# A change to a kernel

A Trainium2 kernel in raw Bass. Each change is traced through the code before it is run; then its result is given, and at the end why.

## The inputs

From the reference program:

~~~python
kernel_name = 'mk_macaron_d2_jaxref_r8_43f048'
~~~

The reference program's inputs, by name, type and shape:

~~~text
L0_attn_x: float32 [4, 512, 256]
L0_attn_Wq: float32 [256, 256]
L0_attn_bq: float32 [256]
L0_attn_Bq: float32 [16, 256]
L0_attn_Aq: float32 [256, 16]
L0_attn_Wk: float32 [256, 256]
L0_attn_bk: float32 [256]
L0_attn_Bk: float32 [16, 256]
L0_attn_Ak: float32 [256, 16]
L0_attn_Wv: float32 [256, 256]
L0_attn_bv: float32 [256]
L0_attn_Bv: float32 [16, 256]
L0_attn_Av: float32 [256, 16]
L0_attn_Wo: float32 [256, 256]
L0_attn_bo: float32 [256]
L0_attn_Bo: float32 [16, 256]
L0_attn_Ao: float32 [256, 16]
L0_ffn_W_base: float32 [256, 256]
L0_ffn_b_base: float32 [256]
L0_ffn_W_router: float32 [8, 256]
L0_ffn_A_w: float32 [8, 8, 256]
L0_ffn_B_w: float32 [8, 256, 8]
L1_attn_wq_down: float32 [256, 96]
L1_attn_q_norm_w: float32 [96]
L1_attn_wq_up: float32 [96, 2048]
L1_attn_wq_rope: float32 [96, 1024]
L1_attn_wkv_down: float32 [256, 64]
L1_attn_kv_norm_w: float32 [64]
L1_attn_wkv_up: float32 [64, 4096]
L1_attn_wk_rope: float32 [256, 64]
L1_attn_wo: float32 [2048, 256]
L1_ffn_gate_weight: float32 [32, 128, 256]
L1_ffn_up_weight: float32 [32, 128, 256]
L1_ffn_down_weight: float32 [32, 256, 128]
L1_ffn_topk_idx: int32 [2048, 4]
L1_ffn_topk_weight: float32 [2048, 4]
~~~

## The kernel

This version passes the check below. Parts that the changes do not touch are left out, as marked.

~~~python
from contextlib import ExitStack
import numpy as np
import concourse.bass as bass
from concourse import mybir
F32 = mybir.dt.float32
BF16 = mybir.dt.bfloat16
I32 = mybir.dt.int32
U32 = mybir.dt.uint32
ALU = mybir.AluOpType
ACT = mybir.ActivationFunctionType
AX = mybir.AxisListType.X
ds = bass.ds
P = 128
B, L, D = 4, 512, 256
TILES = B * L // P
TPB = L // P
KD = D // P
class Link:
    def __init__(self, eng, sem, tick=None):
        self.eng, self.sem, self.base, self.n, self.tick = eng, sem, 0, 0, tick
# ... lines 21 to 33 left out
    for _ in range(3):
        link(dve.scalar_tensor_tensor(out=t, in0=y, scalar=-0.5, in1=y, op0=ALU.mult, op1=ALU.mult))
        link(dve.tensor_tensor(t, t, v, ALU.mult))
        link(dve.scalar_tensor_tensor(out=y, in0=t, scalar=1.5, in1=y, op0=ALU.add, op1=ALU.mult))
def row_scales(dve, link, r):
    for t in range(TILES):
        ins = dve.bn_aggr(r.mv[:, 2 * t:2 * t + 2], r.stats[:, 6 * t:6 * t + 6])
    link(ins)
    var = r.mv[:, :].rearrange("p (j c) -> p j c", c=2)[:, :, 1]
    link(dve.tensor_scalar(r.var[:, :], var, 1e-5, None, ALU.add))
    inverse_root(dve, link, r.var[:, :], r.rstd[:, :], r.tmp[:, :])
def layernorm(dve, r, b, xn, xn_ready):
    normal_rows(dve, r.x, b, r.mv, r.rstd, b * TPB, xn, xn_ready)
def row_stats(dve, r, b):
    for j in range(TPB):
        t = b * TPB + j
        ins = dve.bn_stats(r.stats[:, ds(6 * t, 6)], r.x[:, ds(t * D, D)])
    return ins
class Rows:
    def __init__(self, ctx, nc):
        def sb(n, cols):
            return ctx.enter_context(nc.sbuf_tensor(n, [P, cols], F32))
        self.x, self.stats, self.mv = sb("x", TILES * D), sb("x_stats", 6 * TILES), sb("x_mv", 2 * TILES)
        self.var, self.rstd, self.tmp = sb("x_var", TILES), sb("x_rstd", TILES), sb("x_tmp", TILES)
NE, TOPK, INTER = 32, 4, 128
NC = TILES * TOPK
NBLK = 96
assert NBLK >= B * L * TOPK // P + NE - 1
class Scales:
    def __init__(self, ctx, nc, tag, cols):
        def sb(n, w):
            return ctx.enter_context(nc.sbuf_tensor(f"{tag}_{n}", [P, w], F32))
        self.mv, self.var, self.rstd, self.tmp = sb("mv", 2 * cols), sb("var", cols), sb("rstd", cols), sb("tmp", cols)
def batch_scales(dve, link, r, b, sc):
    for j in range(TPB):
        t = b * TPB + j
        ins = dve.bn_aggr(sc.mv[:, 2 * j:2 * j + 2], r.stats[:, 6 * t:6 * t + 6])
    link(ins)
    var = sc.mv[:, :].rearrange("p (j c) -> p j c", c=2)[:, :, 1]
    link(dve.tensor_scalar(sc.var[:, :], var, 1e-5, None, ALU.add))
    inverse_root(dve, link, sc.var[:, :], sc.rstd[:, :], sc.tmp[:, :])
def normal_rows(dve, x, b, mv, rstd, first, out, ready):
    for j in range(TPB):
        t = b * TPB + j
        dve.tensor_scalar(out[:, j * D:(j + 1) * D], x[:, t * D:(t + 1) * D], mv[:, 2 * (first + j):2 * (first + j) + 1],
                          rstd[:, first + j:first + j + 1], ALU.subtract, ALU.mult).then_inc(ready, 1)
def split3(pool, step, src, rest, hi, mid, lo, done):
# ... lines 81 to 83 left out
    pool.tensor_tensor(lo, rest, mid, ALU.subtract).then_inc(done, 1)
def scatter(pool, c, slot, rows_dram, row, done):
    pool.indirect_dma_start(out=rows_dram, out_offset=bass.IndirectOffsetOnAxis(ap=slot[:, c:c + 1], axis=0),
                            in_=row, in_offset=None).then_inc(done, 16)
# ... lines 88 to 94 stand in the diff
    iota8, NREST = iota[:, 0:E], len(rest_loads(None, None))
    NT = len(Q_PART) * HD
    KC = NT + 3
    SLOT = H * L
# ... lines 99 to 101 left out
    F1, F2 = 7, 25
    QSC, QLN, QT, QK, QV = 0, 1, 2, 3, 7
# ... lines 104 to 127 left out
        for step, js in ((2, (0, 1)), (3, (2,)), (4, (3,))):
# ... lines 129 to 143 left out
    with ExitStack() as ctx:
        def sb(n, shape, dt=F32):
            return ctx.enter_context(nc.sbuf_tensor(f"a0_{n}", shape, dt))
        def ps(n, cols=512):
            return ctx.enter_context(nc.psum_tensor(f"a0_{n}", [P, cols], F32))
        def sem(n):
            return ctx.enter_context(nc.semaphore(f"a0_{n}"))
        QS = ring[:, 0:SLOT].bitcast(BF16)
        KS = ring[:, SLOT:2 * SLOT].bitcast(BF16)
        W, CHUNKS = NE * NC, NE * NC // 512
        free = 2 * SLOT
        def scratch(cols, dt=F32):
            nonlocal free
            t = ring[:, free:free + (cols if dt != BF16 else cols // 2)]
# ... lines 158 to 170 stand in the diff
        gap, ex, den, g1, g2 = (sb(n, [P, 4]) for n in ("gap", "ex", "den", "g1", "g2"))
        oh, G = sb("oh", [P, 32]), sb("G", [P, 32])
        hid, hidT = sb("hid", [P, TPB * E * R]), sb("hidT", [E * R + 1, L])
        xn, xT, xd = sb("xn", [P, TPB * D]), sb("xT", [P, KD * L]), sb("xd", [P, TPB * D])
        qf, rest, part = sb("qf", [P, 2 * L]), sb("rest", [P, L]), sb("part", [P, 2 * 3 * L], BF16)
        V = sb("V", [P, 3 * TPB * H * 32])
        Pr = sb("P", [P, 2 * HPG * L])
# ... lines 178 to 184 stand in the diff
        (dstep, pstep, ptick, u_ready, u_free, s_ready, exp_done, pv_done, o_copied, t_ready, t_free, w_ready) = (sem(n) for n in (
            "dstep", "pstep", "ptick", "u_ready", "u_free", "s_ready", "exp_done", "pv_done", "o_copied", "t_ready",
            "t_free", "w_ready"))
        w_free = [sem(f"w_free{i}") for i in range(2)]
        (fn_ready, main_read, h_copied, gap_ready, ex_ready, h_gated, an_ready, xd_ready, o_read, biased, qf_ready, part_ready,
         nm_ready, mpart_ready, ones_set, pads_in, max_in, hid_ones) = (sem(n) for n in (
             "fn_ready", "main_read", "h_copied", "gap_ready", "ex_ready", "h_gated", "an_ready", "xd_ready", "o_read",
# ... lines 192 to 200 stand in the diff
        def turned(eng, key):
            eng.wait_ge(t_ready, t_index[key] + 1)
# ... lines 203 to 212 left out
        def _(pe):
# ... lines 214 to 225 left out
            def side(i, p):
# ... lines 227 to 250 left out
                for key in main_units(i, p):
# ... lines 252 to 254 left out
                    if kind == "m":
                        _, n, b, j = key
# ... lines 257 to 260 left out
                    elif kind == "l":
                        _, n, b, c = key
                        emptied(pe, ("h", n, b))
                        for j in range(2):
                            ins = pe.matmul(out[:, j * D:(j + 1) * D], hidT[:, (2 * c + j) * P:(2 * c + j + 1) * P],
                                            wlora[0:65, 0:D], start=True, stop=True)
                    elif kind == "qk":
# ... lines 268 to 274 stand in the diff
                    else:
# ... lines 276 to 282 stand in the diff
                                ins = pe.matmul(out[:, j * D:(j + 1) * D], xT[:, o:o + P], w(k, 2 if kind == "v" else 3, 0, D),
                                                start=(k == 0), stop=(k == KD - 1))
# ... lines 285 to 303 left out
            def values(st):
# ... lines 305 to 311 left out
                pe.wait_ge(exp_done, 4 * st + 4)
                for c in range(HPG):
                    o = ((g // 4 % 3) * TPB + kt) * H + (g % 4) * HPG + c
                    ins = pe.matmul(psO[32 * c:32 * c + 32, :], V[:, o * 32:(o + 1) * 32],
                                    Pr[:, ((kt % 2) * 4 + c) * L:((kt % 2) * 4 + c + 1) * L],
# ... lines 317 to 340 stand in the diff
                for n in (2 * (p % 2), 2 * (p % 2) + 1):
# ... lines 342 to 346 left out
                    values(4 * (g - 2) + kt - 1)
# ... lines 348 to 360 stand in the diff
                for t in range(3):
                    act.dma_start(QS[NT + t:NT + t + 1, o:o + HPG * L], mpart[:, t * P:(t + 1) * P]).then_inc(max_in, 16)
            def side(i, p):
# ... lines 364 to 366 left out
                for key in turn_units(i, p):
                    kind = key[0]
# ... lines 369 to 386 left out
                for key in main_units(i, p):
# ... lines 388 to 392 left out
                    elif kind == "qk":
# ... lines 394 to 398 left out
                        act.activation(qf[:, (c % 2) * L:(c % 2 + 1) * L], bank(key)[:, :], ACT.Identity,
                                       bias=bias_qk[:, n:n + 1], scale=1.0 if c % 2 else HD ** -0.5).then_inc(free_of(key), 1)
                        released(act, key)
                        act.sem_inc(qf_ready, 1)
                    elif kind == "v":
                        _, b, u = key
# ... lines 405 to 410 left out
                        act.copy(V[:, o:o + 2 * H * 32].rearrange("p (j c) -> p j c", c=32)[:, :, 0:HD],
                                 bank(key)[:, :].rearrange("p (j c) -> p j c", c=HD)).then_inc(free_of(key), 1)
                if ffn_at(i, p, 5):
                    k = chain(*ffn_at(i, p, 5))
# ... lines 415 to 425 stand in the diff
                    if live(g - 2):
                        st = 4 * (g - 2) + kt
                        act.wait_ge(s_ready, 4 * st + c + 1)
                        if st >= 2 and c == 0:
                            act.wait_ge(pv_done, st - 1)
                        o = ((kt % 2) * 4 + c) * L
                        act.activation(Pr[:, o:o + L], psS[c % 2][:, :], ACT.Exp).then_inc(exp_done, 1)
# ... lines 433 to 439 left out
        def _(dve):
# ... lines 441 to 470 left out
            def normalise(g):
# ... lines 472 to 476 left out
                ao = AO[:, :].rearrange("p (t f) -> p t f", t=TPB)[:, :, a:a + HPG * HD]
                dve.tensor_tensor(ao.rearrange("p t (a d) -> p t a d", d=HD), o[:, :, :, 0:HD],
                                  rc.unsqueeze(3).to_broadcast([P, TPB, HPG, HD]), ALU.mult).then_inc(t_free, 1)
# ... lines 480 to 494 stand in the diff
                link(dve.tensor_copy(start[:, 1:NE], ec(run)[:, 0:NE - 1, NC - 1]))
                link(dve.tensor_tensor(cnt, ec(run)[:, :, NC - 1], start, ALU.subtract))
                link(dve.tensor_scalar(cnti, cnt, float(P - 1), None, ALU.add))
                link(dve.tensor_scalar(cnti, cnti, 7, None, ALU.logical_shift_right))
                link(dve.tensor_copy(nbf, cnti))
                link(dve.tensor_tensor_scan(bend, one[:, 0:1].to_broadcast([P, NE]), nbf, 0.0, ALU.mult, ALU.add))
                link(dve.tensor_tensor(off, bend, nbf, ALU.subtract))
                dve.scalar_tensor_tensor(out=off, in0=off, scalar=float(P), in1=start, op0=ALU.mult,
                                         op1=ALU.subtract).then_inc(based, 1)
                link(dve.tensor_scalar(past, bend, iota[:, NBLK:NBLK + 1], None, ALU.is_le))
                link(dve.tensor_reduce(owners, past, AX, ALU.add))
                dve.tensor_scalar(owner, owners, float(NE - 1), None, ALU.min).then_inc(owned, 1)
# ... lines 507 to 514 left out
            def add(key, b, u):
                produced(dve, key)
                xj = x[:, (b * TPB + 2 * u) * D:(b * TPB + 2 * u + 2) * D]
                return dve.tensor_tensor(xj, bank(key)[:, :], xj, ALU.add).then_inc(free_of(key), 1)
            def side(i, p):
                g = 4 * i + p // 8
# ... lines 521 to 537 stand in the diff
                        turned(dve, (("x", 1, 3, 1), ("q", 3, KD - 1), ("x", 2, 1, 1), ("x", 2, 2, 1))[b])
# ... lines 539 to 565 left out
                if ffn_at(i, p, 12) and ffn_at(i, p, 12)[0] == 2:
                    b = ffn_at(i, p, 12)[1]
                    if b >= 1:
                        dve.wait_ge(placed[(b - 1) % 2], 16 * TPB * TOPK * ((b - 1) // 2 + 1))
# ... lines 570 to 578 stand in the diff
                if 0 <= b < B:
# ... lines 580 to 582 left out
                    if p == OST:
                        for u in range(2):
                            released(dve, ("p", b, u))
                        link(row_stats(dve, r, b))
                    if p == OSC:
                        batch_scales(dve, link, r, b, s2)
# ... lines 589 to 599 stand in the diff
                    if live(g):
# ... lines 601 to 607 left out
        @block.gpsimd
        def _(pool):
            step = Link(pool, pstep, ptick)
# ... lines 611 to 637 stand in the diff
                    xj = x[:, (b * TPB + j) * D:(b * TPB + j + 1) * D]
                    pool.tensor_tensor(xj, xj, bias_o, ALU.add).then_inc(biased, 1)
                pool.wait_ge(biased, TPB * (b + 1))
# ... lines 641 to 656 left out
            def rows(b, lo, hi):
                if b == 0 and lo == 0:
                    pool.wait_ge(rows_clear, 16 * 12)
                for n in range(lo, hi):
                    j = n // TOPK
# ... lines 662 to 689 stand in the diff
                         part[0:3, 0:L].unsqueeze(1).to_broadcast([3, n, L])).then_inc(pads_in, 16)
            def clear(lo, hi):
                w = zero.shape[1]
                rows = rows_dram.rearrange("(p j) d -> p (j d)", p=P)
                for n in range(lo, hi):
                    sp.dma_start(rows[:, n * w:(n + 1) * w], zero).then_inc(rows_clear, 16)
            for i in range(-2, B + 2):
# ... lines 697 to 714 left out
                if i in (0, 1):
                    if i == 0:
                        sp.wait_ge(owned, 1)
                        sp.dma_start(block_expert[0:1, :], owner[0:NBLK, 0:1]).then_inc(owner_in, 16)
                        sp.wait_ge(zeroed, 1)
                    clear(6 * i, 6 * i + 6)
# ... lines 721 to 740 stand in the diff
            return ctx.enter_context(nc.sbuf_tensor(f"{tag}_{n}", shape, dt))
        def ps(n):
            return [ctx.enter_context(nc.psum_tensor(f"{tag}_{n}{i}", [P, 512], F32)) for i in range(2)]
        def sem(n):
# ... lines 745 to 758 stand in the diff
        def _(sp):
            def load(g):
                if g >= NX:
                    sp.wait_ge(turned, GRP * (g - NX + 1))
                o = (g % NX) * GRP * D
# ... lines 764 to 797 stand in the diff
                if b < NBLK:
                    act.wait_ge(turned, b + 1)
                    if b >= 2:
                        act.wait_ge(gu_done, b - 1)
                    act.copy(xgT[:, (b % 2) * D:(b % 2 + 1) * D], psX[b % 2][:, 0:D]).then_inc(xT_ready, 1)
                m = b - 1
                if 0 <= m < NBLK:
                    act.wait_ge(gu_done, m + 1)
                    if m >= 2:
                        act.wait_ge(hm_ready, m - 1)
                    act.activation(sg[:, (m % 2) * P:(m % 2 + 1) * P], psG[m % 2][:, 0:P], ACT.Silu).then_inc(sg_ready, 1)
# ... lines 809 to 817 stand in the diff
                    act.wait_ge(made, h + 1)
                    o = h * P + (DR if h % 2 == 0 else 0)
                    act.copy(la.qw[:, o:o + KVR], (psX + psG)[h % 4][0:QR, 0:KVR]).then_inc(kept, 1)
                for c in range(PAIRS):
                    act.wait_ge(made, H1 + c + 1)
                    act.copy(la.vo[:, c * D:(c + 1) * D], (psX + psG)[c % 4][:, 0:D]).then_inc(kept, 1)
                act.copy(la.identb[:, :], ident[:, :])
                act.copy(la.mask[:, :], la.maskf[:, :])
        @block.vector
        def _(dve):
            for b in range(NBLK + 1):
                if b < NBLK:
                    dve.wait_ge(sg_ready, b + 1)
                    if b >= 2:
                        dve.wait_ge(h_turned, b - 1)
                    dve.tensor_tensor(hm[:, (b % 2) * P:(b % 2 + 1) * P], psG[b % 2][:, P:2 * P],
                                      sg[:, (b % 2) * P:(b % 2 + 1) * P], ALU.mult).then_inc(hm_ready, 1)
                m = b - 1
                if 0 <= m:
                    dve.wait_ge(h_turned, m + 1)
                    if m >= 2:
                        dve.wait_ge(y_done, m - 1)
# ... lines 840 to 854 stand in the diff
            expert = {}
            for b in range(-1, NBLK + 2):
                m = b + 1
                if m < NBLK:
                    g = m // GRP
                    if m % GRP == 0:
                        pe.wait_ge(block_in[g % NX], 16 * (g // NX + 1))
# ... lines 862 to 908 left out
H1, DN, DR, DV, QR, KVR = 16, 128, 64, 128, 96, 64
ND = QR + KVR + DR
PAIRS = H1 // 2
class Latent:
    def __init__(self, ctx, nc):
        def sb(n, shape, dt=F32):
            return ctx.enter_context(nc.sbuf_tensor(f"la_{n}", shape, dt))
# ... lines 916 to 920 left out
        self.maskf, self.mask, self.identb = sb("maskf", [P, P]), sb("mask", [P, P], BF16), sb("identb", [P, P], BF16)
# ... lines 922 to 925 left out
        self.loads, self.loaded = latent_loads(self, a, self.qup, self.kup, self.vup, self.wo), loaded
def latent_stage(nc, r, ident, la, slot, rows_dram, placed):
    AT = {3: 0, 2: 512, 0: 896, 1: 1024}
    BANKS = ((3,), (2, 0), (1,))
# ... lines 930 to 936 left out
    with ExitStack() as ctx:
        def sb(n, shape, dt=F32):
            return ctx.enter_context(nc.sbuf_tensor(f"a1_{n}", shape, dt))
        def sem(n):
            return ctx.enter_context(nc.semaphore(f"a1_{n}"))
# ... lines 942 to 948 stand in the diff
        nb, sums, rec = ([sb(f"{n}{i}", [P, 4]) for i in range(2)] for n in ("nb", "sums", "rec"))
        pr, prT = [sb(f"pr{i}", [P, NS]) for i in range(2)], [sb(f"prT{i}", [P, NS]) for i in range(2)]
        xd, mv, var, rstd, tmp = sb("xd", [P, TPB * D]), sb("mv", [P, 8]), sb("var", [P, 4]), sb("rstd", [P, 4]), sb("tmp", [P, 4])
        psA = ctx.enter_context(nc.psum_tensor("a1_psA", [P, 1536], F32))
        psP = ctx.enter_context(nc.psum_tensor("a1_psP", [P, 1536], F32))
        psU = ctx.enter_context(nc.psum_tensor("a1_psU", [P, 512], F32))
        psO = ctx.enter_context(nc.psum_tensor("a1_psO", [P, 512], F32))
# ... lines 956 to 960 left out
        block = ctx.enter_context(nc.Block())
# ... lines 962 to 1234 left out
    cT, one = scale * np.concatenate([c, c], 1).T, np.full((DR, L), scale, f)
# ... lines 1236 to 1256 left out
def ffn_layout(a):
    g = lambda n: np.asarray(a["L0_ffn_" + n])
    E, R = g("A_w").shape[0:2]
# ... lines 1260 to 1269 left out
def moe_layout(a):
# ... lines 1271 to 1273 left out
    cols = lambda t: t.reshape(TILES, P, TOPK).transpose(1, 0, 2).reshape(P, NC)
    return {"mo_w": np.concatenate([gu, g("down_weight").transpose(2, 0, 1).reshape(INTER, -1)], 1),
            "mo_idx": cols(g("topk_idx")), "mo_weight": cols(g("topk_weight"))}
# ... lines 1277 to 1286 stand in the diff
            return ctx.enter_context(nc.sbuf_tensor(n, shape, dt))
        def sem(n):
# ... lines 1289 to 1298 stand in the diff
        early, middle, late = [load(4), load(5)], [load(0), load(2)], [load(1), load(3)]
        tiles_of = lambda lo, hi: (r.x[:, lo * TPB * D:hi * TPB * D].rearrange("p (t d) -> p t d", d=D),
                                   a["x"].rearrange("b (t p) d -> p (b t) d", p=P)[:, lo * TPB:hi * TPB, :])
        xv = out.rearrange("b (t p) d -> p (b t) d", p=P)
        with ExitStack() as c:
            fs = lambda n, shape, dt=F32: c.enter_context(nc.sbuf_tensor(n, shape, dt))
            wmain, wlora = fs("wmain", [P, a["ff_main"].shape[1]]), fs("wlora", [65, D])
            aw = fs("aw", [P, a["at_w"].shape[1]])
# ... lines 1307 to 1334 stand in the diff
    host = {"x": np.asarray(inputs["L0_attn_x"]), **ffn_layout(inputs), **attention_layout(inputs), **moe_layout(inputs),
            **latent_layout(inputs), **constants()}
# ... lines 1337 to 1345 left out
~~~

## The check

Each version is built for the chip and then run in the instruction-level simulator with its race detector on. The run must end, and the outputs must be finite and agree with the reference within bounds. A version can fail by a data race, a semaphore race, a deadlock, NaN or inf, wrong values, a read of memory that it has not written, or a refusal by the build. The simulator fills memory that was never written with NaN and refuses most reads of bytes that still belong to an earlier tile.

## Change 1, to the kernel above

~~~diff
--- before.py
+++ after.py
@@ -88,7 +88,8 @@
 H, HD, HPG = 16, 16, 4
 GROUPS = B * H // HPG
 def first_layer(nc, r, ident, ring, wt, wmain, wlora, iota, bias_qk, bias_v, bias_o, part_dram, slot, rows_dram,
-                placed, early, middle, late, experts_in, weight, block_expert, first_loads, route_loads, rest_loads):
+                placed, early, middle, late, experts_in, weight, block_expert, dest, dest_in, table_dram, spare, first_loads,
+                route_loads, row_loads, rest_loads):
     E, R = 8, 8
     NM = D + E + E * R
     Q_PART, K_PART = (0, 0, 1, 1, 0, 2), (0, 1, 0, 1, 2, 0)
@@ -158,13 +159,15 @@
             free += cols if dt != BF16 else cols // 2
             return t if dt == F32 else t.bitcast(dt)
         counts, cums, run, hot = scratch(W), scratch(W), scratch(W), scratch(W, BF16)
-        upb, oneb, one, idxf0 = scratch(P, BF16), scratch(P, BF16), scratch(1), scratch(NC)
+        lessb, oneb, one, idxf0 = scratch(P, BF16), scratch(P, BF16), scratch(1), scratch(NC)
+        lowi, highi = scratch(NC, I32), scratch(NC, I32)
         start, cnt, nbf, bend, off = (scratch(NE) for _ in range(5))
         cnti, past, owners, owner = scratch(NE, I32), scratch(NE), scratch(1), scratch(1, I32)
         assert free <= 3 * SLOT
-        zero = run
+        zero, place = run, dest[:, 0:NC]
         lora_b, lora_a = ring[0:16, 0:4 * D], ring[0:16, 4 * D:8 * D]
         upper, idx = ring[:, 8 * D:8 * D + P], ring[:, 8 * D + P:8 * D + P + NC].bitcast(I32)
+        number = sb("number", [P, NC], I32)
         ec = lambda t: t.rearrange("p (e c) -> p e c", c=NC)
         fxT = sb("fxT", [P, TPB * D])
         top, topi, idxf = sb("top", [P, 32]), sb("topi", [P, 32], U32), sb("idxf", [P, 32])
@@ -178,7 +181,7 @@
         mx = [sb(f"mx{i}", [P, 16]) for i in range(2)]
         nm, nrest, mpart = sb("nm", [16, P]), sb("nrest", [16, P]), sb("mpart", [16, 3 * P], BF16)
         Osb, AO, rec = sb("Osb", [P, L]), sb("AO", [P, TPB * D]), sb("rec", [P, 16])
-        sa, s2, sd, sf = (Scales(ctx, nc, f"a0_s{n}", TPB) for n in ("a", "2", "d", "f"))
+        sa, s2, sd = (Scales(ctx, nc, f"a0_s{n}", TPB) for n in ("a", "2", "d"))
         AOT, fxn = xT, xn
         psU, psS, psW = ([ps(f"ps{n}{i}") for i in range(2)] for n in "USW")
         psO, psT = ps("psO"), ps("psT")
@@ -192,9 +195,10 @@
              "biased", "qf_ready", "part_ready", "nm_ready", "mpart_ready", "ones_set", "pads_in", "max_in", "hid_ones"))
         part_saved, terms_in = ([sem(f"{n}{i}") for i in range(2)] for n in ("part_saved", "terms_in"))
         (first_in, route_in, rest_in, v_padded, hot_ready, counted, drained, scanned, based, absorbed, kept, zeroed,
-         rows_clear, owned, owner_in, merged, counts_read) = (sem(n) for n in ("first_in", "route_in", "rest_in", "v_padded", "hot_ready", "counted", "drained",
+         rows_clear, owned, owner_in, rows_in, slots_ready, place_ready, table_clear, entered) = (sem(n) for n in ("first_in", "route_in", "rest_in", "v_padded", "hot_ready", "counted", "drained",
                                          "scanned", "based", "absorbed", "kept", "zeroed", "rows_clear",
-                                         "owned", "owner_in", "merged", "counts_read"))
+                                         "owned", "owner_in", "rows_in", "slots_ready", "place_ready",
+                                         "table_clear", "entered"))
         ABSORB = [(k, c) for c in range(4) for k in range(KD)]
         ab_bank = lambda n: (psU + psS)[n % 4][:, 0:D]
         block = ctx.enter_context(nc.Block())
@@ -268,7 +272,7 @@
                         _, b, c = key
                         emptied(pe, ("q", b, KD - 1))
                         if b == 0 and c == 0:
-                            pe.wait_ge(merged, 4)
+                            pe.wait_ge(kept, 4)
                         for k in range(KD):
                             ins = pe.matmul(out[:, :], w(k, c % 2, (c // 2) * P, (c // 2 + 1) * P), xT[:, k * L:(k + 1) * L],
                                             start=(k == 0), stop=(k == KD - 1))
@@ -276,7 +280,7 @@
                         _, b, u = key
                         emptied(pe, ("q" if kind == "v" else "ao", b, KD - 1))
                         if kind == "v" and b == 0 and u == 0:
-                            pe.wait_ge(merged, 8)
+                            pe.wait_ge(kept, 8)
                         for j in range(2):
                             for k in range(KD):
                                 o = k * L + (2 * u + j) * P
@@ -317,24 +321,33 @@
                                     start=(kt == 0), stop=(kt == TPB - 1), tile_position=(0, 32 * c),
                                     skip_group_check=True)
                 ins.then_inc(pv_done, 1)
-            def absorb():
-                pe.wait_ge(rest_in, 16 * NREST)
-                for n, (k, c) in enumerate(ABSORB):
+            def count():
+                pe.wait_ge(hot_ready, 1)
+                for q in range(CHUNKS):
+                    c = slice(q * 512, (q + 1) * 512)
+                    if q >= 2:
+                        pe.wait_ge(drained, q - 1)
+                    pe.matmul(psU[q % 2][:, :], oneb, hot[:, c], start=True, stop=True)
+                    pe.matmul(psS[q % 2][:, :], lessb, hot[:, c], start=True, stop=True).then_inc(counted, 1)
+            def absorb(lo, hi):
+                if lo == 0:
+                    pe.wait_ge(rest_in, 16 * NREST)
+                    pe.wait_ge(drained, CHUNKS)
+                for n in range(lo, hi):
+                    k, c = ABSORB[n]
                     if n >= 4:
                         pe.wait_ge(kept, n - 3)
                     pe.matmul(ab_bank(n), lora_b[:, c * D + k * P:c * D + (k + 1) * P], lora_a[:, c * D:(c + 1) * D],
                               start=True, stop=True).then_inc(absorbed, 1)
-            pe.wait_ge(hot_ready, 1)
-            for q in range(CHUNKS):
-                c = slice(q * 512, (q + 1) * 512)
-                pe.matmul((psU + psS)[q][:, :], oneb, hot[:, c], start=True, stop=True)
-                pe.matmul((psW + [psO, psT])[q][:, :], upb, hot[:, c], start=True, stop=True).then_inc(counted, 1)
             pe.wait_ge(first_in, 16 * len(first_loads))
-            pe.wait_ge(drained, CHUNKS)
             pe.wait_ge(hid_ones, 1)
             for i, p in points:
                 if i == -2 and p == F1 + 5:
-                    absorb()
+                    count()
+                if i == -2 and p == F1 + 9:
+                    absorb(0, 4)
+                if i == -1 and p == QK + 2:
+                    absorb(4, 8)
                 if i == 0 and p == 0:
                     pe.wait_ge(kept, 8)
                 g, kt = 4 * i + p // 8, p // 2 % 4
@@ -348,13 +361,8 @@
                 side(i, p)
         @block.scalar
         def _(act):
-            for dst, src in route_loads(idx, upper):
+            for dst, src in route_loads(idx, upper, number[:, :]):
                 act.dma_start(dst, src).then_inc(route_in, 16)
-            for q in range(CHUNKS):
-                act.wait_ge(counted, q + 1)
-                c = slice(q * 512, (q + 1) * 512)
-                act.copy(counts[:, c], (psU + psS)[q][:, :])
-                act.copy(cums[:, c], (psW + [psO, psT])[q][:, :]).then_inc(drained, 1)
             def max_rows(g):
                 act.wait_ge(mpart_ready, g + 1)
                 o = (g // 4 % 2) * SLOT + (g % 4) * HPG * L
@@ -415,11 +423,11 @@
                     act.wait_ge(gap_ready, k + 1)
                     act.activation(ex[:, :], gap[:, :], ACT.Exp).then_inc(ex_ready, 1)
                 if i == -2 and p == F1 + 5:
-                    act.wait_ge(scanned, 1)
-                    act.wait_ge(counts_read, 1)
-                    for n in range(len(ABSORB)):
-                        act.wait_ge(absorbed, n + 1)
-                        act.mul(counts[:, n * D:(n + 1) * D], ab_bank(n), 0.5).then_inc(kept, 1)
+                    for q in range(CHUNKS):
+                        act.wait_ge(counted, q + 1)
+                        c = slice(q * 512, (q + 1) * 512)
+                        act.copy(counts[:, c], psU[q % 2][:, :])
+                        act.copy(cums[:, c], psS[q % 2][:, :]).then_inc(drained, 1)
             for i, p in points:
                 g, kt = 4 * i + p // 8, p // 2 % 4
                 for c in (2 * (p % 2), 2 * (p % 2) + 1):
@@ -480,15 +488,36 @@
             def first_rows(b):
                 if b == 0:
                     dve.wait_ge(first_in, 16 * len(first_loads))
-                link(row_stats(dve, r, b))
-                batch_scales(dve, link, r, b, sf)
-                if b >= 1:
+                    link(row_stats(dve, r, b))
+                    batch_scales(dve, link, r, b, sa)
+                    normal_rows(dve, x, b, sa.mv, sa.rstd, 0, fxn, fn_ready)
+                else:
                     turned(dve, ("q", b - 1, KD - 1))
-                normal_rows(dve, x, b, sf.mv, sf.rstd, 0, fxn, fn_ready)
+                    normal_rows(dve, x, b, r.mv, r.rstd, b * TPB, fxn, fn_ready)
+            def one_hot():
+                dve.wait_ge(route_in, 16 * 4)
+                link(dve.tensor_copy(idxf0, idx))
+                dve.tensor_scalar(lessb, upper, -1.0, None, ALU.add)
+                dve.tensor_tensor(ec(hot), idxf0.unsqueeze(1).to_broadcast([P, NE, NC]),
+                                  iota[:, 0:NE].unsqueeze(2).to_broadcast([P, NE, NC]), ALU.is_equal).then_inc(hot_ready, 1)
+            def absorb(lo, hi):
+                if lo == 0:
+                    dve.wait_ge(rest_in, 16 * NREST)
+                    dve.tensor_scalar(bias_qk[:, 0:KD], bias_qk[:, 0:KD], HD ** -0.5, None, ALU.mult)
+                for n in range(lo, hi):
+                    k, c = ABSORB[n]
+                    dve.wait_ge(absorbed, n + 1)
+                    w = wt[:, (k * 4 + c) * D:(k * 4 + c + 1) * D]
+                    dve.scalar_tensor_tensor(out=w, in0=ab_bank(n), scalar=0.5, in1=w, op0=ALU.mult, op1=ALU.add).then_inc(kept, 1)
+            def places():
+                dve.wait_ge(slots_ready, 1)
+                dve.tensor_scalar(lowi, slot[:, :], P - 1, None, ALU.bitwise_and)
+                link(dve.tensor_scalar(highi, slot[:, :], 7, None, ALU.logical_shift_right))
+                dve.scalar_tensor_tensor(out=place, in0=lowi, scalar=float(NBLK), in1=highi, op0=ALU.mult,
+                                         op1=ALU.add).then_inc(place_ready, 1)
             def scan():
                 dve.wait_ge(drained, CHUNKS)
                 dve.tensor_tensor_scan(run, one[:, 0:1].to_broadcast([P, W]), counts, 0.0, ALU.mult, ALU.add).then_inc(scanned, 1)
-                dve.tensor_scalar(wlora[64:65, :], wlora[64:65, :], 0.5, None, ALU.mult)
             def bases():
                 dve.wait_ge(scanned, 1)
                 dve.memset(start[:, 0:1], 0.0)
@@ -521,17 +550,26 @@
                 if p in NRM and live(g - 3):
                     normalise(g - 3)
                 if i == -2 and p == F1 + 1:
-                    scan()
+                    dve.tensor_scalar(wlora[64:65, :], wlora[64:65, :], 0.5, None, ALU.mult)
+                    one_hot()
                 if i == -2 and p == F1 + 7:
-                    dve.wait_ge(rest_in, 16 * NREST)
-                    dve.tensor_scalar(bias_qk[:, 0:KD], bias_qk[:, 0:KD], HD ** -0.5, None, ALU.mult)
-                    bases()
+                    dve.wait_ge(rows_in, 16)
+                    for late_batch in range(1, B):
+                        row_stats(dve, r, late_batch)
                 if i == -1 and p == QT:
+                    absorb(0, 4)
                     first_rows(1)
-                if i == -1 and p == F1 + 7:
-                    dve.tensor_scalar(weight[:, :], weight[:, :], 0.5, None, ALU.mult)
                 if i == -1 and QK < p <= QK + 4:
                     terms(p - QK - 1)
+                if i == -1 and p == QK + 2:
+                    absorb(4, 8)
+                if i == -1 and p == F1 + 7:
+                    scan()
+                if i == -1 and p == F1 + 12:
+                    dve.tensor_scalar(weight[:, :], weight[:, :], 0.5, None, ALU.mult)
+                    bases()
+                if i == 1 and p == 0:
+                    places()
                 if ffn_at(i, p, 0) and ffn_at(i, p, 0) != (1, 1):
                     n, b = ffn_at(i, p, 0)
                     if n == 2:
@@ -570,9 +608,14 @@
                     normal_rows(dve, x, b, sd.mv, sd.rstd, 0, xd, xd_ready)
                 b = i + 1
                 if 0 <= b < B:
-                    if p == QSC:
+                    if p == QSC and b == 0:
+                        row_scales(dve, link, r)
+                    elif p == QSC:
                         batch_scales(dve, link, r, b, sa)
-                    if p == QLN:
+                    if p == QLN and b == 0:
+                        turned(dve, ("x", 1, b, 1))
+                        normal_rows(dve, x, b, r.mv, r.rstd, 0, xn, an_ready)
+                    elif p == QLN:
                         turned(dve, ("x", 2, 0, 1) if b == B - 1 else ("x", 1, b, 1))
                         normal_rows(dve, x, b, sa.mv, sa.rstd, 0, xn, an_ready)
                 b = i - 1
@@ -589,11 +632,6 @@
             dve.memset(oneb, 1.0)
             dve.memset(one, 1.0)
             dve.memset(hidT[64:65, :], 1.0).then_inc(hid_ones, 1)
-            dve.wait_ge(route_in, 16 * 3)
-            link(dve.tensor_copy(idxf0, idx))
-            dve.tensor_copy(upb, upper)
-            dve.tensor_tensor(ec(hot), idxf0.unsqueeze(1).to_broadcast([P, NE, NC]),
-                              iota[:, 0:NE].unsqueeze(2).to_broadcast([P, NE, NC]), ALU.is_equal).then_inc(hot_ready, 1)
             for i, p in points:
                 g, kt = 4 * i + p // 8, p // 2 % 4
                 for qt in (2 * (p % 2), 2 * (p % 2) + 1):
@@ -611,27 +649,30 @@
             pool.memset(part[0:3, 0:L], 1.0).then_inc(ones_set, 1)
             step(pool.memset(V[:, :], 0.0))
             pool.memset(V[:, :].rearrange("p (n c) -> p n c", c=32)[:, :, HD:HD + 1], 1.0).then_inc(v_padded, 1)
-            def route():
-                pool.wait_ge(drained, CHUNKS)
-                step(pool.tensor_tensor(cums, cums, counts, ALU.subtract))
-                pool.sem_inc(counts_read, 1)
-                pool.wait_ge(scanned, 1)
-                step(pool.tensor_tensor(cums, cums, run, ALU.add))
-                for n, (k, c) in enumerate(ABSORB):
-                    w = wt[:, (k * 4 + c) * D:(k * 4 + c + 1) * D]
-                    pool.wait_ge(kept, n + 1)
-                    pool.tensor_tensor(w, counts[:, n * D:(n + 1) * D], w, ALU.add).then_inc(merged, 1)
-                pool.wait_ge(based, 1)
-                step(pool.tensor_tensor(ec(cums), ec(cums), off.unsqueeze(2).to_broadcast([P, NE, NC]), ALU.add))
-                step(pool.tensor_tensor(cums, cums, hot, ALU.mult))
-                n = W
-                while n > NC:
-                    n //= 2
-                    step(pool.tensor_tensor(cums[:, 0:n], cums[:, 0:n], cums[:, n:2 * n], ALU.add))
-                step(pool.tensor_copy(slot[:, :], cums[:, 0:NC]))
-            def clean():
-                pool.memset(zero, 0.0).then_inc(zeroed, 1)
-                pool.wait_ge(zeroed, 1)
+            def route(part):
+                if part == 0:
+                    pool.wait_ge(drained, CHUNKS)
+                    pool.wait_ge(scanned, 1)
+                    pool.wait_ge(based, 1)
+                    step(pool.tensor_tensor(cums, cums, run, ALU.add))
+                    step(pool.tensor_tensor(ec(cums), ec(cums), off.unsqueeze(2).to_broadcast([P, NE, NC]), ALU.add))
+                elif part == 1:
+                    step(pool.tensor_tensor(cums, cums, hot, ALU.mult))
+                    n = W
+                    while n > NC:
+                        n //= 2
+                        step(pool.tensor_tensor(cums[:, 0:n], cums[:, 0:n], cums[:, n:2 * n], ALU.add))
+                else:
+                    pool.tensor_copy(slot[:, :], cums[:, 0:NC]).then_inc(slots_ready, 1)
+                    pool.wait_ge(slots_ready, 1)
+                    pool.memset(zero, 0.0).then_inc(zeroed, 1)
+            def entry(lo, hi):
+                if lo == 0:
+                    pool.wait_ge(table_clear, 16)
+                    pool.wait_ge(place_ready, 1)
+                for c in range(lo, hi):
+                    scatter(pool, c, place, table_dram, number[:, c:c + 1], entered)
+                pool.wait_ge(entered, 16 * hi)
             def bias(b):
                 pool.wait_ge(an_ready, TPB * (b + 1))
                 for j in range(TPB):
@@ -662,28 +703,33 @@
                     pool.wait_ge(xd_ready, b * TPB + j + 1)
                     scatter(pool, b * TPB * TOPK + n, slot, rows_dram, xd[:, j * D:(j + 1) * D], placed[b % 2])
                 pool.wait_ge(placed[b % 2], 16 * (b // 2 * TPB * TOPK + hi))
-            route()
             for i in range(-2, B + 2):
                 b = i + 1
                 if live(4 * i - 1):
                     maxima(4 * i - 1)
-                if 0 <= b < B:
-                    bias(b)
-                    for c in range(4 if b >= 1 else 0):
+                if 1 <= b < B:
+                    for c in range(4):
                         terms(b, c)
-                    if b == 0:
-                        clean()
                 for q, lo, hi in ((0, 0, 4), (1, 4, 10), (2, 10, 16)):
                     if 0 <= i - 2 < B:
                         rows(i - 2, lo, hi)
                     if live(4 * i + q):
                         maxima(4 * i + q)
+                    if i == 0:
+                        route(q)
+                    if i in (1, 2, 3):
+                        n = 22 + 21 * (i - 2)
+                        entry(n + 7 * q if i > 1 else (0, 8, 15)[q], n + 7 * q + 7 if i > 1 else (8, 15, 22)[q])
+                    if q == 0 and 0 <= i < B:
+                        bias(i)
         @block.sync
         def _(sp):
             for dst, src in first_loads:
                 sp.dma_start(dst, src).then_inc(first_in, 16)
+            sp.dma_start(*row_loads).then_inc(rows_in, 16)
             for dst, src in rest_loads(lora_b, lora_a):
                 sp.dma_start(dst, src).then_inc(rest_in, 16)
+            sp.dma_start(table_dram.rearrange("(p n) o -> p (n o)", p=P), spare).then_inc(table_clear, 16)
             sp.wait_ge(ones_set, 1)
             n = KS.shape[1] // L
             sp.dma_start(KS[NT:KC, :].rearrange("p (n q) -> p n q", q=L),
@@ -721,20 +767,23 @@
                 if i == 2:
                     sp.wait_ge(rows_clear, 16 * 12)
                     sp.wait_ge(owner_in, 16)
+                    sp.wait_ge(place_ready, 1)
                     for dst, src in early:
                         sp.dma_start(dst, src).then_inc(experts_in, 16)
                 if i == B - 1:
                     sp.wait_ge(s_ready, 16 * 4 * (B - 1))
                     for dst, src in middle:
                         sp.dma_start(dst, src).then_inc(experts_in, 16)
+            sp.wait_ge(entered, 16 * NC)
+            sp.dma_start(dest[:, :], table_dram.rearrange("(p n) o -> p (n o)", p=P)).then_inc(dest_in, 16)
             sp.wait_ge(s_ready, 16 * 4 * B)
             for dst, src in late:
                 sp.dma_start(dst, src).then_inc(experts_in, 16)
 def moe_stage(nc, tag, r, ident, weights, weights_in, slot, half_weight, block_expert, rows_dram, placed,
-              out_dram, latent):
+              out_dram, dest, dest_in, latent, result):
     x = r.x
     GU, DW = weights[:, 0:NE * KD * 2 * INTER], weights[:, NE * KD * 2 * INTER:]
-    GRP, NX, NP = 4, 2, 8
+    GRP, NX, NP, NY = 4, 2, 4, 8
     NGRP = NBLK // GRP
     with ExitStack() as ctx:
         def sb(n, shape, dt=F32):
@@ -745,14 +794,14 @@
             return ctx.enter_context(nc.semaphore(f"{tag}_{n}"))
         xg = sb("xg", [P, NX * GRP * D])
         xgT, sg, hm, hT, ys = sb("xgT", [P, 2 * D]), sb("sg", [P, 2 * P]), sb("hm", [P, 2 * P]), sb("hT", [P, 2 * P]), sb("ys", [P, 8 * D])
-        pk = xg
+        pk = [t[:, i * TOPK * D:(i + 1) * TOPK * D] for t in (xg, ys) for i in range(2)]
         psX, psG, psH, psY = ps("psX"), ps("psG"), ps("psH"), ps("psY")
         turned, xT_ready, gu_done, sg_ready, hm_ready, h_turned, hT_ready, y_done, y_copied, added = (
             sem(n) for n in ("turned", "xT_ready", "gu_done", "sg_ready", "hm_ready",
                              "h_turned", "hT_ready", "y_done", "y_copied", "added"))
         made, kept = sem("made"), sem("kept")
         block_in = [sem(f"block_in{i}") for i in range(NX)]
-        saved = [sem(f"saved{i}") for i in range(4)]
+        saved = [sem(f"saved{i}") for i in range(NY)]
         picked = [sem(f"picked{i}") for i in range(NP)]
         block = ctx.enter_context(nc.Block())
         @block.sync
@@ -764,34 +813,34 @@
                 sp.dma_start(xg[:, o:o + GRP * D].rearrange("p (j d) -> p j d", d=D),
                              rows_dram[g * GRP * P:(g + 1) * GRP * P, :].rearrange("(j p) d -> p j d", p=P)
                              ).then_inc(block_in[g % NX], 16)
-            def save(n):
-                sp.wait_ge(y_copied, 2 * n + 2)
-                o = (n % 4) * 2 * D
-                sp.dma_start(out_dram[2 * n * P:(2 * n + 2) * P, :].rearrange("(j p) d -> p j d", p=P),
-                             ys[:, o:o + 2 * D].rearrange("p (j d) -> p j d", d=D)).then_inc(saved[n % 4], 16)
-            if latent is not None:
-                for dst, src in latent.loads:
-                    sp.dma_start(dst, src).then_inc(latent.loaded, 16)
             for h in range(2):
                 sp.wait_ge(placed[h], 16 * TPB * TOPK * B // 2)
             for g in range(NX):
                 load(g)
-            for g in range(NGRP):
-                if g + NX < NGRP:
-                    load(g + NX)
-                for n in range(GRP // 2 * g, GRP // 2 * (g + 1)):
-                    save(n)
+            if latent is not None:
+                for dst, src in latent.loads:
+                    sp.dma_start(dst, src).then_inc(latent.loaded, 16)
+            for g in range(NX, NGRP):
+                load(g)
+            for n in range(NY):
+                sp.wait_ge(saved[n], 16 * (NBLK // NY))
+            for t in range(TILES + NP):
+                if t >= NP:
+                    sp.wait_ge(added, (t - NP + 1) * TOPK)
+                if t < TILES:
+                    sp.dma_start(pk[t % NP], out_dram[t * P * TOPK:(t + 1) * P * TOPK, :].rearrange("(p k) d -> p (k d)", k=TOPK)
+                                 ).then_inc(picked[t % NP], 16)
+                if t >= NP and result is not None:
+                    out, written = result
+                    sp.dma_start(out[:, t - NP, :], x[:, (t - NP) * D:(t - NP + 1) * D]).then_inc(written, 16)
+            if result is not None:
+                sp.wait_ge(result[1], 16 * TILES)
         @block.gpsimd
         def _(pool):
-            for n in range(4):
-                pool.wait_ge(saved[n], 16 * NBLK // 8)
-            for c in range(NC):
-                if c >= NP:
-                    pool.wait_ge(added, c - NP + 1)
-                j = c % NP
-                pool.indirect_dma_start(out=pk[:, j * D:(j + 1) * D], out_offset=None, in_=out_dram,
-                                        in_offset=bass.IndirectOffsetOnAxis(ap=slot[:, c:c + 1], axis=0)
-                                        ).then_inc(picked[j], 16)
+            pool.wait_ge(dest_in, 16)
+            for b in range(NBLK):
+                pool.wait_ge(y_copied, b + 1)
+                scatter(pool, b, dest, out_dram, ys[:, (b % NY) * D:(b % NY + 1) * D], saved[b % NY])
         @block.scalar
         def _(act):
             for b in range(NBLK + 3):
@@ -809,9 +858,9 @@
                 m = b - 3
                 if 0 <= m:
                     act.wait_ge(y_done, m + 1)
-                    if m >= 8:
-                        act.wait_ge(saved[m // 2 % 4], 16 * (m // 8))
-                    act.copy(ys[:, (m % 8) * D:(m % 8 + 1) * D], psY[m % 2][:, 0:D]).then_inc(y_copied, 1)
+                    if m >= NY:
+                        act.wait_ge(saved[m % NY], 16 * (m // NY))
+                    act.copy(ys[:, (m % NY) * D:(m % NY + 1) * D], psY[m % 2][:, 0:D]).then_inc(y_copied, 1)
             if latent is not None:
                 la = latent
                 for h in range(H1):
@@ -840,15 +889,15 @@
                     dve.tensor_copy(hT[:, (m % 2) * P:(m % 2 + 1) * P], psH[m % 2][:, 0:P]).then_inc(hT_ready, 1)
             for t in range(TILES):
                 xt = x[:, t * D:(t + 1) * D]
+                dve.wait_ge(picked[t % NP], 16 * (t // NP + 1))
                 for c in range(t * TOPK, (t + 1) * TOPK):
-                    j = c % NP
-                    dve.wait_ge(picked[j], 16 * (c // NP + 1))
                     if c % TOPK:
                         dve.wait_ge(added, c)
-                    dve.scalar_tensor_tensor(out=xt, in0=pk[:, j * D:(j + 1) * D], scalar=half_weight[:, c:c + 1],
+                    dve.scalar_tensor_tensor(out=xt, in0=pk[t % NP][:, c % TOPK * D:(c % TOPK + 1) * D], scalar=half_weight[:, c:c + 1],
                                              in1=xt, op0=ALU.mult, op1=ALU.add).then_inc(added, 1)
-                dve.wait_ge(added, (t + 1) * TOPK)
-                dve.bn_stats(r.stats[:, 6 * t:6 * t + 6], xt)
+                if result is None:
+                    dve.wait_ge(added, (t + 1) * TOPK)
+                    dve.bn_stats(r.stats[:, 6 * t:6 * t + 6], xt)
         @block.tensor
         def _(pe):
             pe.wait_ge(weights_in[0], weights_in[1])
@@ -942,7 +991,7 @@
         oT, qT = sb("oT", [P, PAIRS * L]), sb("qT", [QR, L])
         xn, xT, dn, qn = oT[:, 0:1024], oT[:, 1024:2048], oT[:, 2048:2048 + TPB * ND], oT[:, 2944:2944 + TPB * QR]
         kn, kT = sb("kn", [P, TPB * 192]), sb("kT", [P, 2 * L])
-        ss, sv, sr, st, junk = sb("ss", [P, 8]), sb("sv", [P, 8]), sb("sr", [P, 8]), sb("st", [P, 8]), sb("junk", [P, QR])
+        ss, sv, sr, st, junk = sb("ss", [P, 8]), sb("sv", [P, 8]), sb("sr", [P, 8]), sb("st", [P, 8]), la.maskf
         ra, rb = sb("ra", [P, P]), sb("rb", [P, P])
         q = [sb(f"q{i}", [P, L]) for i in range(4)]
         t2 = sb("t2", [P, 2 * L])
@@ -1277,10 +1326,14 @@
 def constants():
     f = np.float32
     return {"c_ident": np.eye(P, dtype=f), "c_iota": np.concatenate([np.broadcast_to(np.arange(NBLK, dtype=f)[None], (P, NBLK)), np.arange(P, dtype=f)[:, None]], 1),
-            "c_upper": np.triu(np.ones((P, P), f), 1)}
+            "c_upper": np.triu(np.ones((P, P), f), 1),
+            "c_number": (P * TOPK * (np.arange(NC) // TOPK) + np.arange(NC) % TOPK)[None].astype(np.int32)
+                        + TOPK * np.arange(P, dtype=np.int32)[:, None],
+            "c_spare": (P * NC + np.arange(P * NBLK) % (P * (NBLK - NC))).astype(np.int32).reshape(P, NBLK)}
 def program(nc, a, out):
     part_dram = nc.dram_tensor("part_dram", (B, 2, 3, D, L), BF16, kind="Internal").ap()
     rows_dram = nc.dram_tensor("rows_dram", (NBLK * P, D), F32, kind="Internal").ap()
+    table_dram = nc.dram_tensor("table_dram", (P * NBLK, 1), I32, kind="Internal").ap()
     outs_dram = nc.dram_tensor("outs_dram", (NBLK * P, D), F32, kind="Internal").ap()
     with ExitStack() as ctx:
         def sb(n, shape, dt=F32):
@@ -1289,10 +1342,10 @@
             return ctx.enter_context(nc.semaphore(n))
         r = Rows(ctx, nc)
         ident, iota = sb("ident", [P, P]), sb("iota", [P, NBLK + 1])
-        slot = sb("slot", [P, NC], I32)
+        slot, dest = sb("slot", [P, NC], I32), sb("dest", [P, NBLK], I32)
         block_expert, weight = sb("block_expert", [1, NBLK], I32), sb("weight", [P, NC])
         arena = sb("arena", [P, NE * (KD * 2 * INTER + D)])
-        experts_in, latent_in, written = (sem(n) for n in ("experts_in", "latent_in", "written"))
+        experts_in, latent_in, written, dest_in = (sem(n) for n in ("experts_in", "latent_in", "written", "dest_in"))
         placed = [[sem(f"m{m}_placed{i}") for i in range(2)] for m in (1, 2)]
         half = arena.shape[1] // 6
         load = lambda c: (arena[:, c * half:(c + 1) * half], a["mo_w"][:, c * half:(c + 1) * half])
@@ -1307,28 +1360,25 @@
             bqk, bv, bo = fs("bqk", [P, 4]), fs("bv", [P, KD]), fs("bo", [P, D])
             first_layer(
                 nc, r, ident, arena, aw, wmain, wlora, iota, bqk, bv, bo[:, :], part_dram, slot, rows_dram, placed[0],
-                early, middle, late, experts_in, weight, block_expert, [
+                early, middle, late, experts_in, weight, block_expert, dest, dest_in, table_dram, a["c_spare"], [
                     tiles_of(0, 1), (wmain[:, :], a["ff_main"]), (wlora[64:65, :], a["ff_bias"]),
                     (wlora[0:64, :], a["ff_lora"]), (ident[:, :], a["c_ident"])],
-                lambda idx, upper: [(idx, a["mo_idx"]), (iota[:, :], a["c_iota"]), (upper, a["c_upper"])],
+                lambda idx, upper, number: [(idx, a["mo_idx"]), (iota[:, :], a["c_iota"]), (upper, a["c_upper"]),
+                                            (number, a["c_number"])],
+                tiles_of(1, B),
                 lambda lora_b, lora_a: [
                     (lora_b, a["at_lora_b"]), (lora_a, a["at_lora_a"]), (aw[:, :], a["at_w"]), (bqk[:, :], a["at_bias_qk"]),
-                    (bv[:, :], a["at_bias_v"]), tiles_of(1, B), (bo[:, :], a["at_bias_o"]), (weight[:, :], a["mo_weight"])])
-        moe = lambda tag, placed, latent: moe_stage(
+                    (bv[:, :], a["at_bias_v"]), (bo[:, :], a["at_bias_o"]), (weight[:, :], a["mo_weight"])])
+        moe = lambda tag, placed, latent, result: moe_stage(
             nc, tag, r, ident, arena[:, :], (experts_in, 16 * 6), slot, weight, block_expert, rows_dram, placed,
-            outs_dram, latent)
+            outs_dram, dest, dest_in, latent, result)
         with ExitStack() as c:
             la = Latent(c, nc)
             with ExitStack() as c2:
                 la.prepare(c2, nc, a, latent_in)
-                moe("m1", placed[0], la)
+                moe("m1", placed[0], la, None)
             latent_stage(nc, r, ident, la, slot, rows_dram, placed[1])
-        moe("m2", placed[1], None)
-        with nc.Block() as block:
-            @block.sync
-            def _(sp):
-                sp.dma_start(xv, r.x[:, :].rearrange("p (t d) -> p t d", d=D)).then_inc(written, 16)
-                sp.wait_ge(written, 16)
+        moe("m2", placed[1], None, (xv, written))
 def kernel(**inputs):
     import concourse.bacc as _bacc
     from concourse.bass_utils import run_bass_kernel_spmd as _run
~~~

### Trace

1. Hunks in order.
- Signature: adds `dest`, `dest_in`, `table_dram`, `spare`, `row_loads`.
- Scratch: `upb` becomes `lessb`; adds `lowi`, `highi`, `place`, `number`; drops `sf`.
- Semaphores: `merged`, `counts_read` leave; `rows_in`, `slots_ready`, `place_ready`, `table_clear`, `entered` arrive.
- PE: `qk` and `v` wait on `kept`; `count()` and a two-part `absorb` use psU/psS.
- Act: the drain moves to i=-2, p=12; the old `mul` evacuation goes.
- DVE: `one_hot`, `absorb`, `places`; scan and bases move; LN scales come from `r.mv`/`r.rstd`.
- Pool: `route` in three parts, `entry` scatters, `bias(i)` later.
- SP: `row_loads`, table preset, `dest` load.
- `moe_stage`: pool scatters ys rows, SP gathers four-row groups, results are stored tile by tile.
- Latent: `junk` is `la.maskf`. Host constants and the `program` wiring follow.

2. Counting arithmetic. `lessb` is strict upper minus 1. Its transposed product with `hot` gives (entries on partitions below p) minus the column total. The old code formed `cums - counts`, the same number. CHUNKS = 32*64/512 = 4. Values stay within -128..0 and 0/-1 are exact in bf16. The removed subtract is accounted for.

3. Count banks. q=0,1 write psU0/psS0 and psU1/psS1. q=2 waits `drained` 1, q=3 waits 2, and act increments `drained` on its second copy, after the psU copy. `absorb(0,4)` waits `drained` 4. Can another unit own psU here? The PE and DVE loops over `n`/`qt` and the wait `i == 0 and p == 0: kept 8` suggest that psU and psS belong to score work starting at i=0; the bank choice for side units is left out. The old absorb already used psU at i=-2, p=12.

4. Absorb. n=0..3 fill psU0, psU1, psS0, psS1 at i=-2, p=16. DVE evacuates them at i=-1, p=2 with `absorbed n+1`. n=4 waits `kept` 1, n=7 waits `kept` 4. `ABSORB` has c outermost, so `kept` 4 completes q and k weights and `kept` 8 completes v and o. The waits in `qk` and `v` match. PE reaches n=4 at p=5 after qk c=0,1; DVE reaches it after `terms(1)`, so no cycle appears. The op reads one PSUM and one SBUF tensor, which is legal for VectorE.

5. Does the late absorb collide with QS? `lora_b`/`lora_a` occupy ring columns 0..2047 on partitions 0..15, inside QS for b=0. PE reads them until n=7 at i=-1, p=5. DVE runs `terms(2)` and `terms(3)` at p=6,7, after waiting `absorbed` 8, so a QS load that needs either of those is ordered. A load of c=0 alone would not be. The SP load lines are left out, so this remains a risk rather than a finding.

6. Scratch size: 3*2048 + 1024 + 128 + 1 + 64 + 128 + 160 + 66 = 7715 columns, under 8192. SBUF growth is 256 + 384 bytes less the small `sf`; in the latent stage `junk` returns 384 bytes for `dest`. `junk` now has 128 columns rather than 96; its uses are left out.

7. Layernorm. Batches 1..3 get `row_stats` at i=-2, p=14, after `rows_in` 16. `row_scales` runs at i=-1, p=0; the linked `row_stats` of batch 0 between puts their completion behind a wait. `first_rows(b>=1)` uses statistics of x before its FFN update, as wanted. Batch 0 has new statistics from the earlier stage, as the old batch scale at QSC needed. `fxn` aliases `xn`: QLN writes at p=1, and `first_rows(1)` at p=2 first waits `turned` of `("q",0,1)`.

8. Late `rest_in` wait. DVE now first waits it at i=-1, p=2, while `an_ready` rises at p=1. Could pool read `bias_o` too early? `bias(0)` now follows `route(0)` at i=0, which waits `based`; `bases()` runs at i=-1, p=19, after `rest_in`. This closes. `bias_qk` scaling precedes `kept` 4 on DVE, hence act's read of qk. The `weight` scaling at p=19 also follows `rest_in`.

9. Route and zero. `route(0)` waits `scanned` and `based`, so DVE has finished reading `run`. Part 2 copies `slot`, waits `slots_ready`, then clears `run`; its own earlier read of `run` was stepped. SP waits `zeroed` before clearing. SP now blocks at i=0 until pool q=2; the printed dependencies need only terms already handled earlier in that iteration. `early` overwrites the scratch columns 16384..24575, but waits `rows_clear`, `owner_in` and the new `place_ready`, which covers `lowi`, `highi` and the earlier reads.

10. Places. For slot s, place = (s & 127)*96 + (s >> 7), below 12288 and exact in fp32. The single link on `highi` follows `lowi` on the same FIFO engine. Entry ranges are 0-8-15-22, then 22-29-36-43, then 43-50-57-64: all 64 once. Pool waits `table_clear` 16 and `place_ready` first. SP waits `entered` 1024 before reading the table and overwriting `place` inside `dest`. Every table word is written by the preset.

11. Spare destinations repeat every 4096. Within one column, 96*(p-p') is a multiple of 4096 only at a difference of 128, so indices are unique in one DMA. The Trainium skill's DMA page requires unique indices within a scatter. Across blocks a repeat needs a distance of 32 or 64. Scatter b+8 needs `y_copied`, which act gives only after `saved[b % 8]`, so repeated rows are never in flight together.

12. Expert outputs. ys slot is b%8: act m=8 waits `saved[0]` 16, m=95 waits `saved[7]` 176. SP waits 16*12 = 192 on each before gathering. `number` is 512*(c//4)+4p+c%4, matching `(p k) d` of tile t. `pk` has two 1024-column halves in each of xg and ys. Full `saved` implies the last transpose and scatter reads are complete.

13. Gather ring. t=4 waits `added` 4; t=19 waits 64. DVE waits `picked[t%4]` 16*(t//4+1), one DMA in flight per semaphore. Result tile 0 leaves after `added` 4, and nothing writes it later. Final wait is 16*16, satisfied by 16 stores. Skipping `bn_stats` in m2 leaves no visible reader unfed. Latent loads move after two xg loads and depend on nothing later on SP.

14. Weighing. No printed line yields a certain fault. The riskiest access is PE's late read of `lora_a`/`lora_b` beside the QS load; it is closed for loads needing `terms(2)` or later by DVE's wait on `absorbed` 8, and otherwise open in unseen lines. A possible shape use of `junk` is a lesser risk. The forecast is a pass.

Verdict before the run: it passes the check (chance of passing: 73 in 100).

### Result

The version failed with a data race.

~~~text
RaceCondition: Single-core race (core 0)
WRITE(arena) without proper synchronization with prior op READ(arena) which is PE instruction #50, but this WRITE is only synchronized with PE instructions through #48. The current op is SDMA packets on HWDGE queue of SP (qSPDynamicHW) engines 0,1,2,3,4,5,6,7,8,9,10,11,12,13,14,15 (#17 on engine 0).
Prior Instruction I-134 :  PE Matmult wait:S[a0_kept]>=2 out=[dt.float32@a0_psU1_set:[[512, 128], [1, 256]]] in=[dt.float32@arena_set+1536:[[24576, 16], [1, 256]], dt.float32@arena_set+640:[[24576, 16], [1, 128]]] start_tensor_calc=True stop_tensor_calc=True tile_size=(32, 128) tile_position=(0, 0)  update:S[a0_absorbed]++1
Current Instruction I-5836 :  SP DMACopy wait:S[a0_part_saved1]>=16 out=[dt.bfloat16@arena_set:[[49152, 16], [512, 8], [1, 512]]] in=[dt.bfloat16@part_dram_set:[[512, 16], [8192, 8], [1, 512]]] queue=qSPDynamicHW mode=Copy oob_is_err=True cce_op=AluOpType.bypass single_packet=False ant_dge_precooked=True  update:S[a0_terms_in0]+=16
~~~

## Trying a fix

Step 5 left this risk open. PE #50 waits `kept` 2, so n = 5, reading `lora_b` column 640 and `lora_a` column 1536. The QS load after `part_saved1` is ordered only through #48, n = 3. Before any term load SP must see `absorbed` 8, since PE's last lora read raises it.

~~~diff
--- before.py
+++ after.py
@@ -740,4 +740,5 @@
                 for n in range(lo, hi):
                     sp.dma_start(rows[:, n * w:(n + 1) * w], zero).then_inc(rows_clear, 16)
+            sp.wait_ge(absorbed, len(ABSORB))
             for i in range(-2, B + 2):
                 b = i + 1
~~~

The wait stands before SP's loop, so every later term load follows all eight `lora_a` and `lora_b` reads. Those reads need only `kept` 4, from DVE at i=-1, p=2, and PE reaching p=5. The first two terms likely need no save by SP, so no cycle is expected. No space or count changes. The remaining risk is a left-out SP dependency, or a second race in the moved routing and gather work; a pass is likelier. Chance of passing: 75 in 100.

The patched version passed the check.

The run confirms that waiting for `absorbed` to reach `len(ABSORB)` removes the reported race and causes no deadlock in the simulator; the patched version was not run on a chip. The patch cures the fault and keeps the late `absorb`. Its place before the loop also holds back SP work that need not wait, likely the first part saves. That those saves are not needed earlier was a guess at left-out lines. The moved hunks were not tested singly. Two labels in the try are wrong. #48 cannot be n = 3 if #50 is n = 5, since PE issues the qk matmuls for c = 0 and c = 1 between n = 3 and n = 4; so n = 4 is uncovered as well. Column 1536 is counted in `arena`; within `lora_a` it is column 512.

## Why change 1 failed

The deciding rule, that an overwrite needs a semaphore path from another engine's read, comes from the message; the Trainium skill's overview says engines synchronize only through semaphores. Before the change PE issued all eight absorb matmuls ahead of any qk, and matmuls complete in program order, so every qk result implied those reads. A chip has the same unordered pair and could corrupt o-projection or v weights; the save and reload make an actual loss unlikely (not run).

The trace in hindsight. Step 5 found the exact overlap, "ring columns 0..2047 on partitions 0..15, inside QS for b=0", and wrote "A load of c=0 alone would not be". It left the matter as a risk. Step 14 called the access closed for loads needing `terms(2)` or later and forecast a pass.

Printed code spoke against that weighing. The qk weight slice `(c // 2) * P` makes c=0,1 the q and k of eight heads, a loadable half, and DVE finishes `terms(0)` and `terms(1)` before reaching `absorb(4, 8)`. The old order, with every absorb matmul ahead of all qk, was the protection being removed, and step 5 never compared it.

Step 4's waits hold, but they guard the weights and banks, not the operands' bytes. The patched version leaves those waits as they were and adds SP's own. The sum in step 6 recounts to 7715. The `junk` doubt of step 14 also stands in the patched version, where it did no harm to the check.

To carry over. When part of a computation moves later and its operands alias a buffer loaded by DMA, find a semaphore path from its last read to the first load of those columns, starting from the earliest data that could trigger the load.
